# A change to a kernel

A Trainium2 kernel in raw Bass. Each change is traced through the code before it is run; then its result is given, and at the end why.

## The inputs

From the reference program:

~~~python
kernel_name = 'mk_decoder_postln_d1_seqx_r4_000eb5'
~~~

The reference program's inputs, by name, type and shape:

~~~text
x: float32 [1, 2048, 256]
ctx_1024: float32 [1, 1601, 256]
L0_attn_Wq: float32 [256, 512]
L0_attn_Wk: float32 [256, 512]
L0_attn_Wv: float32 [256, 512]
L0_attn_Wo: float32 [512, 256]
L0_attn_bo: float32 [256]
L0_xattn_Wq: float32 [256, 256]
L0_xattn_bq: float32 [256]
L0_xattn_Wk: float32 [256, 256]
L0_xattn_bk: float32 [256]
L0_xattn_Wv: float32 [256, 256]
L0_xattn_bv: float32 [256]
L0_xattn_Wo: float32 [256, 256]
L0_xattn_bo: float32 [256]
L0_ffn_gate_w: float32 [16, 256]
L0_ffn_w1: float32 [16, 128, 256]
L0_ffn_w3: float32 [16, 128, 256]
L0_ffn_w2: float32 [16, 256, 128]
L0_ffn_sw1: float32 [128, 256]
L0_ffn_sw3: float32 [128, 256]
L0_ffn_sw2: float32 [256, 128]
~~~

## The kernel

This version passes the check below. Parts that the changes do not touch are left out, as marked.

~~~python
from contextlib import ExitStack
import concourse.bass as bass
from concourse import mybir
F32 = mybir.dt.float32
BF16 = mybir.dt.bfloat16
F32R = mybir.dt.float32r
ALU = mybir.AluOpType
ACT = mybir.ActivationFunctionType
X = mybir.AxisListType.X
P = 128
SEQ, DIM = 2048, 256
KEYS = 1601
TILES = SEQ // P
CHUNK = 512
CHUNKS = SEQ // CHUNK
TPC = CHUNK // P
DK = DIM // P
S_HEADS, S_DH = 8, 64
S_HID = S_HEADS * S_DH
SF = S_HID // P
S_SCALE = S_DH ** -0.5
C_HEADS, C_DH = 16, 16
C_SCALE = C_DH ** -0.5
GROUP = 4
GROUPS = C_HEADS // GROUP
KT = -(-KEYS // P)
LASTK = KEYS - (KT - 1) * P
VW = P // GROUP
SPLIT = 6
LEVELS = 3
SROWS = SPLIT * C_DH
Q_LEVEL = (0, 0, 0, 1, 1, 2)
K_LEVEL = (0, 1, 2, 0, 1, 0)
PIECES = 4
PW = -(-KEYS // PIECES)
UNITS = TPC * GROUP * PIECES
SPLIT_STEPS = 6
LEAD = KT + 4
EXPERTS, HID, TOPK = 16, 128, 4
FFN = EXPERTS + 1
EW = 2 * DK * HID + DIM
W_SLOTS = 4
AHEAD = 3
GATE_FIRST = (CHUNKS - 1) * TPC
EPS = 1e-5
R3 = -(-(5 * 1024 + DK * KEYS + 3 * DK * DIM) // 8) * 8
def krows(kt):
    return P if kt < KT - 1 else LASTK
def piece(n):
    at = 0 if n == 0 else PW + (n - 1) * (PW - 1)
    return at, PW if n == 0 else PW - 1
assert sum(piece(n)[1] for n in range(PIECES)) == KEYS and LASTK > 0
def decoder_layer(nc, a, out):
    with ExitStack() as ctx:
        def sb(name, shape, dt=F32):
            return ctx.enter_context(nc.sbuf_tensor(name, shape, dt))
        def sem(name):
            return ctx.enter_context(nc.semaphore(name))
        kparts_d = nc.dram_tensor("kparts_d", (LEVELS, DIM, KEYS), BF16).ap()
        qparts_d = nc.dram_tensor("qparts_d", (LEVELS, DIM, SEQ), BF16).ap()
        psum = ctx.enter_context(nc.psum_tensor("psum", [P, 8 * CHUNK], F32))
        def bank(n, w=1):
            return psum[:, n * CHUNK:(n + w) * CHUNK]
        MAX_BANKS = (3, 6, 7)
        ST_BANKS = 3
# ... lines 66 to 104 left out
        def early(name, shape):
            return in_attention.enter_context(nc.sbuf_tensor(name, shape, F32))
# ... lines 107 to 111 left out
        KW = C_HEADS * KEYS // 2
# ... lines 113 to 115 left out
        def r2(at, n):
            return region2[:, at:at + n]
# ... lines 118 to 132 left out
        def r3(at, n, **k):
            return region3[:, at:at + n]
# ... lines 135 to 153 left out
        def sems(*names):
            return [sem(n) for n in names]
# ... lines 156 to 191 left out
        def units_until(step):
            return min(CHUNKS * GROUPS * UNITS, -(-UNITS * (step + 1 + LEAD) // KT))
        STEPS = CHUNKS * GROUPS * KT
# ... lines 195 to 214 left out
            def load_weights(e):
                slot = e % W_SLOTS
                if e >= W_SLOTS:
                    sp.wait_ge(w_lo_ready, e - W_SLOTS + 1)
                for n, name in enumerate(("w1T", "w3T")):
                    src = a[name][:, e, :] if e < EXPERTS else a["s" + name]
                    sp.dma_start(w_raw[:, slot, n * DK * HID:(n + 1) * DK * HID].rearrange("p (k n) -> p k n", k=DK),
                                 src.rearrange("(k p) n -> p k n", p=P)).then_inc(ld_w[slot], 16)
                sp.dma_start(w_raw[:, slot, 2 * DK * HID:EW],
                             a["w2T"][:, e, :] if e < EXPERTS else a["sw2T"]).then_inc(ld_w[slot], 16)
            def stack_queries(G):
                c, g = divmod(G, GROUPS)
                if G == 0:
                    sp.wait_ge(q_written, 16 * CHUNKS)
                if G >= 4:
                    sp.wait_ge(st_ready, GROUP * KT * (G - 3))
                for b in range(SPLIT):
                    sp.dma_start(
                        qstack[C_DH * b:C_DH * b + C_DH, g, :, :],
                        qparts_d[Q_LEVEL[b], g * GROUP * C_DH:(g + 1) * GROUP * C_DH,
                                 c * CHUNK:(c + 1) * CHUNK].rearrange("(h d) n -> d h n", d=C_DH)
                    ).then_inc(q_stacked[g], 16)
            def stack_max(G):
                sp.wait_ge(maxT_copied, G + 1)
                for k in range(LEVELS):
                    sp.dma_start(qstack[SROWS + k:SROWS + k + 1, G % GROUPS, :, :],
                                 maxT[GROUP * k:GROUP * k + GROUP, G % 2, :]).then_inc(max_stacked, 16)
            n = CHUNKS * GROUPS
            for G in range(n + 2):
                if G < n:
                    stack_queries(G)
                if G >= 2:
                    stack_max(G - 2)
                if G == 2:
                    sp.wait_ge(vc_ready, KT)
                    for e in range(W_SLOTS):
                        load_weights(e)
            for e in range(W_SLOTS, FFN):
                load_weights(e)
            for t in range(TILES):
                sp.wait_ge(out_ready, t + 1)
                sp.dma_start(out[t * P:(t + 1) * P, :], x_sb[:, t, :]).then_inc(out_written, 16)
            sp.wait_ge(out_written, 16 * TILES)
        @block.gpsimd
        def _(pool):
            n = [0]
            def link(ins):
                n[0] += 1
                ins.then_inc(pool_step, 1)
                pool.wait_ge(pool_step, n[0])
            pool.memset(context, 0.0).then_inc(zeros_ready, 1)
            link(pool.memset(ident[:, :], 0.0))
            link(pool.memset(half_neg[:, :], -0.5))
            link(pool.affine_select(out=ident[:, :], in_=ident[:, :], compare_op=ALU.not_equal, fill=1.0,
                                    base=0, pattern=[[-1, P]], channel_multiplier=1))
            pool.tensor_copy(ident_b[:, :], ident[:, :]).then_inc(consts_ready, 1)
            link(pool.memset(sel_f[:, :], 0.0))
            for part in range(2):
                link(pool.affine_select(out=sel_f[:, :], in_=sel_f[:, :], compare_op=ALU.not_equal, fill=1.0,
                                        base=-EXPERTS * part, pattern=[[-1, EXPERTS]], channel_multiplier=1))
            pool.tensor_copy(expert_sel[:, :], sel_f[:, :]).then_inc(sel_ready, 1)
            pool.memset(zero_gate[:, :, :], 0.0).then_inc(zero_ready, 1)
            pool.wait_ge(ld_x, 16)
            pool.wait_ge(ld_bias, 16 * 7)
            for t in range(TILES):
                pool.tensor_tensor(x_sb[:, t, :], x_sb[:, t, :], bo_row[:, :], ALU.add).then_inc(x_biased, 1)
            pool.wait_ge(ctx_ready, 1)
            link(pool.memset(vals, 0.0))
            pool.memset(vals[:, :, :, C_DH:C_DH + 1], 1.0).then_inc(zeros_ready, 1)
            pool.wait_ge(zeros_ready, 2)
            pool.memset(region1[SROWS:SROWS + LEVELS, 0:KW], 1.0 + 0x3F80 * 2.0 ** -23).then_inc(zeros_ready, 1)
            pool.wait_ge(zeros_ready, 3)
            def inverse_deviation(var, done, t, w):
                pool.wait_ge(var, t + 1)
                at = t % TPC if w == 1 else 0
                pool.tensor_tensor(rstd[:, at:at + w], var_eps[:, at:at + w], half_neg[:, 0:w],
                                   ALU.pow).then_inc(done, 1)
            def second_part_x2(c, k):
                pool.wait_ge(x2_hi_ready, DK * c + k + 1)
                part = (slice(None), k, slice(c * CHUNK, (c + 1) * CHUNK))
                pool.tensor_tensor(x2_lo[part], attnT[:, k, :], x2_hi[part].bitcast(F32),
                                   ALU.subtract).then_inc(x2_lo_ready, 1)
            def second_part_w(e):
                pool.wait_ge(w_hi_ready, e + 1)
                pool.tensor_tensor(w_lo[:, e, :], w_raw[:, e % W_SLOTS, :], w_hi[:, e, :].bitcast(F32),
                                   ALU.subtract).then_inc(w_lo_ready, 1)
            for t in range(TILES):
                inverse_deviation(b_var, b_rstd, t, 1)
            for t in range(TILES):
                pool.wait_ge(x1T_ready, t + 1)
                pool.tensor_tensor(x_sb[:, t, :], x_sb[:, t, :], boc_row[:, :], ALU.add).then_inc(x1_biased, 1)
            for c in range(CHUNKS - 1):
                inverse_deviation(c_var, c_rstd, c, TPC)
                for k in range(DK):
                    second_part_x2(c, k)
            for e in range(FFN):
                second_part_w(e)
                if e == 6:
                    inverse_deviation(c_var, c_rstd, CHUNKS - 1, TPC)
                if e in (8, 9):
                    second_part_x2(CHUNKS - 1, e - 8)
            for c in range(CHUNKS):
                inverse_deviation(d_var, d_rstd, c, TPC)
        @block.scalar
        def _(act):
            act.dma_start(wk_s, a["L0_attn_Wk"].rearrange("(k p) n -> p k n", p=P)).then_inc(ld_wk, 16)
            act.dma_start(x_sb[:, :, :], a["x"].rearrange("(t p) n -> p t n", p=P)).then_inc(ld_x, 16)
            act.dma_start(wo_s, a["L0_attn_Wo"].rearrange("(f p) n -> p f n", p=P)).then_inc(ld_wo, 16)
            act.dma_start(bo_row[:, :], a["L0_attn_bo"].rearrange("(a n) -> a n", a=1).broadcast_to([P, DIM])).then_inc(ld_bias, 16)
            act.dma_start(bv_row[:, :], a["L0_xattn_bv"].rearrange("(a n) -> a n", a=1).broadcast_to([P, DIM])).then_inc(ld_bias, 16)
            act.dma_start(boc_row[:, :], a["L0_xattn_bo"].rearrange("(a n) -> a n", a=1).broadcast_to([P, DIM])).then_inc(ld_bias, 16)
            act.dma_start(bq_c[:, :], a["bq2"]).then_inc(ld_bias, 16)
            act.dma_start(bk_c[:, :], a["bk2"]).then_inc(ld_bias, 16)
            for k in range(DK):
                act.dma_start(gate_wT[:, k, :], a["gateT"][k * P:(k + 1) * P, :]).then_inc(ld_bias, 16)
            for f in range(SF):
                act.wait_ge(kmax_ready, f + 1)
                act.activation(ekT[:, f, :], bank(4 * (f % 2), 4), ACT.Exp, bias=nkmax[:, f:f + 1],
                               accum_out=ksum[:, f:f + 1]).then_inc(k_exp, 1)
            for t in range(TILES):
                act.wait_ge(ekT_ready, t + 1)
                act.activation(ek[:, t, :], bank(4 + t % 2), ACT.Copy).then_inc(ek_copied, 1)
            act.wait_ge(ld_bias, 16 * 7)
            for f in range(DK):
                act.wait_ge(kc_ready, f + 1)
                act.activation(kf[:, f, :], psum[:, 4 * f * CHUNK:4 * f * CHUNK + KEYS], ACT.Identity,
                               bias=bk_c[:, f:f + 1]).then_inc(kc_copied, 1)
            for i in range(TILES + 13):
                if i < TILES:
                    act.wait_ge(q_centred, i + 1)
                    act.activation(qexp[:, i % 2, :], qexp[:, i % 2, :], ACT.Exp).then_inc(q_exp, 1)
                t = i - 2
                if 0 <= t < TILES:
                    act.wait_ge(qT_ready, t + 1)
                    if t >= 2:
                        act.wait_ge(y_ready, t - 1)
                    act.activation(qsT[:, t % 2, :], bank(2 + t % 2), ACT.Copy).then_inc(qT_copied, 1)
                t = i - 6
                if 0 <= t < TILES:
                    act.wait_ge(x1T_ready, t + 1)
                    act.activation(xT[:, :, t * P:(t + 1) * P],
                                   bank(5)[:, 0:DK * P].rearrange("p (k n) -> p k n", k=DK),
                                   ACT.Copy).then_inc(x1T_copied, 1)
                if (i - 11) % TPC == 0 and 0 <= (i - 11) // TPC < CHUNKS:
                    c = (i - 11) // TPC
                    act.wait_ge(qp_ready, c + 1)
                    if c >= 1:
                        act.wait_ge(q_split, c)
                    for f in range(DK):
                        act.activation(qf[:, f * CHUNK:(f + 1) * CHUNK], bank(6 + f), ACT.Identity,
                                       bias=bq_c[:, f:f + 1]).then_inc(qf_copied, 1)
            def copy_max(G):
                act.wait_ge(maxT_ready, G + 1)
                if G >= 2:
                    act.wait_ge(max_stacked, 16 * LEVELS * (G - 1))
                act.activation(maxT[:, G % 2, :], bank(5).bitcast(BF16)[0:LEVELS * GROUP, 0:CHUNK],
                               ACT.Copy).then_inc(maxT_copied, 1)
            def copy_num(G):
                act.wait_ge(pv_done, KT * (G + 1))
                if G >= 1:
                    act.wait_ge(den_ready, G)
                act.activation(numT[:, :], bank(4), ACT.Copy).then_inc(num_copied, 1)
            def copy_attnT(c, k):
                act.wait_ge(attnT_ready, DK * c + k + 1)
                if c >= 1:
                    act.wait_ge(logits_ready, c)
                    act.wait_ge(x2_lo_ready, DK * c)
                act.activation(attnT[:, k, :], bank(5), ACT.Copy).then_inc(attnT_copied, 1)
            def copy_x2T(c, k):
                act.wait_ge(x2T_ready, DK * c + k + 1)
                if k == 0:
                    act.wait_ge(co_ready, 2 * (c + 1))
                act.activation(attnT[:, k, :], bank(5), ACT.Copy).then_inc(x2T_copied, 1)
                act.wait_ge(x2T_copied, DK * c + k + 1)
                act.activation(x2_hi[:, k, c * CHUNK:(c + 1) * CHUNK], attnT[:, k, :], ACT.Copy).then_inc(x2_hi_ready, 1)
            def copy_logits(c):
                act.wait_ge(logits_ready, c + 1)
                act.activation(logits[:, TPC * c:TPC * (c + 1), :].rearrange("p t e -> p (t e)"),
                               bank(5)[:, 0:TPC * EXPERTS], ACT.Copy).then_inc(logits_copied, 1)
            def exp_gate(call, lo, hi):
                act.wait_ge(gate_centred, call)
                act.activation(gate_work[:, lo:hi, :], gate_work[:, lo:hi, :], ACT.Exp).then_inc(gate_exp, 1)
            def first_part_w(e):
                act.wait_ge(ld_w[e % W_SLOTS], 16 * 3 * (e // W_SLOTS + 1))
                act.activation(w_hi[:, e, :], w_raw[:, e % W_SLOTS, :], ACT.Copy).then_inc(w_hi_ready, 1)
            copy_max(0)
            for G in range(CHUNKS * GROUPS):
                c, g = divmod(G, GROUPS)
                for kt in range(KT):
                    s = KT * G + kt
                    r = krows(kt)
                    if s >= 3:
                        act.wait_ge(pv_done, s - 2)
                    for j in range(GROUP):
                        n = GROUP * s + j
                        act.wait_ge(st_ready, n + 1)
                        act.activation(prob[0:r, s % 3, j, :], bank(n % ST_BANKS)[0:r],
                                       ACT.Exp).then_inc(p_ready, 1)
                    if kt == 1 and G >= 1:
                        copy_num(G - 1)
                    if g == 0 and c >= 1 and kt in (4, 5):
                        copy_attnT(c - 1, kt - 4)
                    if g == 1 and c >= 1 and kt in (4, 5):
                        copy_x2T(c - 1, kt - 4)
                    if g == 1 and c >= 1 and kt == 7:
                        copy_logits(c - 1)
                    if G == CHUNKS * GROUPS - 1 and kt == 6:
                        exp_gate(1, 0, GATE_FIRST)
                    if kt == 11 and G + 1 < CHUNKS * GROUPS:
                        copy_max(G + 1)
            copy_num(CHUNKS * GROUPS - 1)
            act.wait_ge(pv_done, STEPS)
            for e in range(AHEAD):
                first_part_w(e)
            act.wait_ge(gate_turned, 1)
            act.activation(comb[0:2 * EXPERTS, 0:CHUNK], bank(3)[0:2 * EXPERTS], ACT.Copy).then_inc(comb_copied, 1)
            act.activation(comb[0:2 * EXPERTS, CHUNK:3 * CHUNK], bank(6, 2)[0:2 * EXPERTS],
                           ACT.Copy).then_inc(comb_copied, 1)
            def copy_ffn(c):
                act.wait_ge(act_done, FFN * (c + 1))
                if c == 0:
                    act.wait_ge(logits_ready, CHUNKS)
                    act.wait_ge(x2_lo_ready, DK * CHUNKS)
                else:
                    act.wait_ge(ffnN_ready, 2 * c)
                for d in range(DK):
                    act.activation(ffnT[:, d, :], bank(6 + d), ACT.Copy).then_inc(ffn_copied, 1)
            for i in range(CHUNKS * FFN):
                c, e = divmod(i, FFN)
                if e < EXPERTS:
                    act.wait_ge(blend_ready, EXPERTS * c + e + 1)
                    if i >= 1:
                        act.wait_ge(weighted_ready, i)
                    act.activation(blend_s[:, :], bank(4), ACT.Copy, scale=0.5).then_inc(blend_copied, 1)
                act.wait_ge(h_ready, i + 1)
                if i >= 2:
                    act.wait_ge(h_read, i - 1)
                act.activation(tanh_h[:, i % 2, :], bank(2 * (i % 2)), ACT.Tanh, scale=0.5).then_inc(tanh_ready, 1)
                if c == 0 and e + AHEAD < FFN:
                    first_part_w(e + AHEAD)
                act.wait_ge(act_ready, i + 1)
                if i >= 2:
                    act.wait_ge(act_done, i - 1)
                    act.wait_ge(act_lo_ready, i - 1)
                act.activation(act_hi[:, i % 2, :], act_h[:, i % 2, :], ACT.Copy).then_inc(act_hi_ready, 1)
                if c >= 1 and e == 0:
                    copy_ffn(c - 1)
                if i in (1, 2):
                    copy_attnT(CHUNKS - 1, i - 1)
                if i in (6, 7):
                    copy_x2T(CHUNKS - 1, i - 6)
                if i == 8:
                    copy_logits(CHUNKS - 1)
                if i == 9:
                    exp_gate(2, GATE_FIRST, TILES)
                if i == 12:
                    act.wait_ge(gate_turned, 2)
                    act.activation(comb[0:2 * EXPERTS, 3 * CHUNK:SEQ], bank(5)[0:2 * EXPERTS],
                                   ACT.Copy).then_inc(comb_copied, 1)
            copy_ffn(CHUNKS - 1)
        @block.tensor
        def _(pe):
            pe.wait_ge(ld_wk, 16)
            pe.wait_ge(ld_xT, 16)
            for f in range(SF):
                if f >= 2:
                    pe.wait_ge(k_exp, f - 1)
                for n in range(SEQ // CHUNK):
                    for k in range(DK):
                        mm = pe.matmul(bank(4 * (f % 2) + n), wk_s[:, k, f * P:(f + 1) * P],
                                       xT[:, k, n * CHUNK:(n + 1) * CHUNK], start=(k == 0), stop=(k == DK - 1))
                mm.then_inc(kT_ready, 1)
            pe.wait_ge(ld_wv, 16)
            pe.wait_ge(consts_ready, 1)
            pe.wait_ge(k_exp, 3)
            for t in range(TILES + 1):
                if t < TILES:
                    if t >= 4:
                        pe.wait_ge(v_copied, t - 3)
                    for k in range(DK):
                        mm = pe.matmul(bank(t % 4), xT[:, k, t * P:(t + 1) * P], wv_s[:, k, :],
                                       start=(k == 0), stop=(k == DK - 1))
                    mm.then_inc(v_ready, 1)
                if t >= 1:
                    u = t - 1
                    pe.wait_ge(k_exp, 4)
                    if u >= 2:
                        pe.wait_ge(ek_copied, u - 1)
                    for f in range(SF):
                        mm = pe.transpose(bank(4 + u % 2)[:, f * P:(f + 1) * P], ekT[:, f, u * P:(u + 1) * P],
                                          ident[:, :])
                    mm.then_inc(ekT_ready, 1)
            pe.wait_ge(v_copied, TILES)
            pe.wait_ge(ek_copied, TILES)
            for f in range(SF):
                for t in range(TILES):
                    mm = pe.matmul(bank(6)[:, f * P:(f + 1) * P], v_s[:, t, f * P:(f + 1) * P],
                                   ek[:, t, f * P:(f + 1) * P], start=(t == 0), stop=(t == TILES - 1))
            mm.then_inc(ctx_ready, 1)
            pe.wait_ge(ld_ctx, 16)
            pe.wait_ge(ld_cw, 16 * 3)
            for f in range(DK):
                if f == 1:
                    pe.wait_ge(fold_copied, 1)
                for n in range(0, KEYS, CHUNK):
                    w = min(CHUNK, KEYS - n)
                    for k in range(DK):
                        mm = pe.matmul(bank(4 * f + n // CHUNK)[:, 0:w], wk_c[:, k, f * P:(f + 1) * P],
                                       ctxT[:, k, n:n + w], start=(k == 0), stop=(k == DK - 1))
                mm.then_inc(kc_ready, 1)
                if f == 0:
                    pe.wait_ge(ctx_copied, 2)
                    pe.wait_ge(ld_wo, 16)
                    for j in range(SF):
                        mm = pe.matmul(bank(4 + j // 2)[:, (j % 2) * DIM:(j % 2 + 1) * DIM], context[:, j, :],
                                       wo_s[:, j, :], start=True, stop=True)
                    mm.then_inc(fold_ready, 1)
            pe.wait_ge(ld_wq, 16)
            pe.wait_ge(kc_copied, 2)
            for i in range(TILES + 13):
                if i < TILES:
                    if i >= 2:
                        pe.wait_ge(q_centred, i - 1)
                    for k in range(DK):
                        mm = pe.matmul(bank(i % 2), xT[:, k, i * P:(i + 1) * P], wq_s[:, k, :],
                                       start=(k == 0), stop=(k == DK - 1))
                    mm.then_inc(q_ready, 1)
                t = i - 2
                if 0 <= t < TILES:
                    pe.wait_ge(qn_ready, t + 1)
                    if t >= 2:
                        pe.wait_ge(qT_copied, t - 1)
                    for f in range(SF):
                        mm = pe.transpose(bank(2 + t % 2)[:, f * P:(f + 1) * P],
                                          qnorm[:, t % 2, f * P:(f + 1) * P], ident[:, :])
                    mm.then_inc(qT_ready, 1)
                t = i - 3
                if 0 <= t < TILES:
                    pe.wait_ge(qT_copied, t + 1)
                    if t >= 1:
                        pe.wait_ge(y_read, t)
                    for f in range(SF):
                        mm = pe.matmul(bank(4)[:, 0:DIM], qsT[:, t % 2, f * P:(f + 1) * P], fold[:, f, :],
                                       start=(f == 0), stop=(f == SF - 1))
                    mm.then_inc(y_ready, 1)
                t = i - 6
                if 0 <= t < TILES:
                    pe.wait_ge(x1_ready, t + 1)
                    if t >= 1:
                        pe.wait_ge(x1T_copied, t)
                    for k in range(DK):
                        mm = pe.transpose(bank(5)[:, k * P:(k + 1) * P], x_sb[:, t, k * P:(k + 1) * P], ident[:, :])
                    mm.then_inc(x1T_ready, 1)
                if (i - 10) % TPC == 0 and 0 <= (i - 10) // TPC < CHUNKS:
                    c = (i - 10) // TPC
                    pe.wait_ge(x1T_copied, TPC * (c + 1))
                    if c >= 1:
                        pe.wait_ge(qf_copied, DK * c)
                    for f in range(DK):
                        for k in range(DK):
                            mm = pe.matmul(bank(6 + f), wq_c[:, k, f * P:(f + 1) * P],
                                           xT[:, k, c * CHUNK:(c + 1) * CHUNK], start=(k == 0), stop=(k == DK - 1))
                    mm.then_inc(qp_ready, 1)
            pe.wait_ge(q_centred, TILES)
            pe.wait_ge(qT_copied, TILES)
            for t in range(KT):
                r = krows(t)
                if t >= 4:
                    pe.wait_ge(vc_copied, t - 3)
                for k in range(DK):
                    mm = pe.matmul(bank(t % 4)[0:r, 0:DIM], ctxT[:, k, t * P:t * P + r], wv_c[:, k, :],
                                   start=(k == 0), stop=(k == DK - 1))
                mm.then_inc(vc_ready, 1)
            def max_unit(u):
                G, v = divmod(u, UNITS)
                qt, rest = divmod(v, GROUP * PIECES)
                j, n = divmod(rest, PIECES)
                g = G % GROUPS
                at, w = piece(n)
                if v == 0:
                    pe.wait_ge(q_stacked[g], 16 * SPLIT * (G // GROUPS + 1))
                if u >= len(MAX_BANKS):
                    pe.wait_ge(max_read, u - len(MAX_BANKS) + 1)
                pe.matmul(bank(MAX_BANKS[u % len(MAX_BANKS)])[:, 0:w], qstack[0:SROWS, g, j, qt * P:(qt + 1) * P],
                          kstack[0:SROWS, g * GROUP + j, at:at + w], start=True, stop=True).then_inc(max_scores, 1)
            def turn_max(G):
                pe.wait_ge(max_split, G + 1)
                if G >= 1:
                    pe.wait_ge(maxT_copied, G)
                for t in range(TPC):
                    mm = pe.transpose(bank(5).bitcast(BF16)[0:LEVELS * GROUP, t * P:(t + 1) * P],
                                      mlev[:, t, :, :].rearrange("p k h -> p (k h)"), ident_b[:, :])
                mm.then_inc(maxT_ready, 1)
            def scores(s, j):
                G, kt = divmod(s, KT)
                g, r = G % GROUPS, krows(kt)
                n = GROUP * s + j
                if kt == 0 and j == 0:
                    pe.wait_ge(max_stacked, 16 * LEVELS * (G + 1))
                if n >= ST_BANKS:
                    pe.wait_ge(p_ready, n - ST_BANKS + 1)
                pe.matmul(bank(n % ST_BANKS)[0:r], kstack[0:SROWS + LEVELS, g * GROUP + j, kt * P:kt * P + r],
                          qstack[0:SROWS + LEVELS, g, j, :], start=True, stop=True).then_inc(st_ready, 1)
            def weigh(s):
                G, kt = divmod(s, KT)
                g, r = G % GROUPS, krows(kt)
                pe.wait_ge(p_ready, GROUP * (s + 1))
                if kt == 0 and G >= 1:
                    pe.wait_ge(num_copied, G)
                for j in range(GROUP):
                    mm = pe.matmul(bank(4)[VW * j:VW * (j + 1)], vals[0:r, kt, g * GROUP + j, :],
                                   prob[0:r, s % 3, j, :], start=(kt == 0), stop=(kt == KT - 1))
                mm.then_inc(pv_done, 1)
            def turn_num(G):
                pe.wait_ge(num_copied, G + 1)
                if G + 1 < CHUNKS * GROUPS:
                    pe.wait_ge(maxT_copied, G + 2)
                else:
                    pe.wait_ge(attn_ready, G)
                for t in range(TPC):
                    mm = pe.transpose(bank(5)[:, t * P:(t + 1) * P], numT[:, t * P:(t + 1) * P], ident[:, :])
                mm.then_inc(den_ready, 1)
            def turn_attn(c, k):
                pe.wait_ge(attn_ready, GROUPS * (c + 1))
                if k >= 1:
                    pe.wait_ge(attnT_copied, DK * c + k)
                for t in range(TPC):
                    mm = pe.transpose(bank(5)[:, t * P:(t + 1) * P],
                                      attn[:, t, 2 * k:2 * k + 2, :, :].rearrange("p g h d -> p (g h d)"), ident[:, :])
                mm.then_inc(attnT_ready, 1)
            def out_proj(c, half):
                n = 2 * c + half
                pe.wait_ge(attnT_copied, DK * (c + 1))
                if half == 1:
                    pe.wait_ge(co_read, n)
                if n == 0:
                    pe.wait_ge(ld_woc, 16)
                for q in range(2):
                    t = 2 * half + q
                    for k in range(DK):
                        mm = pe.matmul(bank(5)[:, q * DIM:(q + 1) * DIM], attnT[:, k, t * P:(t + 1) * P],
                                       wo_c[:, k, :], start=(k == 0), stop=(k == DK - 1))
                mm.then_inc(co_ready, 1)
            def turn_x2(c, k):
                pe.wait_ge(x2_ready, TPC * (c + 1))
                if k == 0 and c + 1 < CHUNKS:
                    pe.wait_ge(attn_ready, GROUPS * (c + 1) + 1)
                if k >= 1:
                    pe.wait_ge(x2T_copied, DK * c + k)
                for t in range(TPC):
                    mm = pe.transpose(bank(5)[:, t * P:(t + 1) * P],
                                      x_sb[:, TPC * c + t, k * P:(k + 1) * P], ident[:, :])
                mm.then_inc(x2T_ready, 1)
            def gate_logits(c):
                pe.wait_ge(x2T_copied, DK * (c + 1))
                if c == 0:
                    pe.wait_ge(ld_bias, 16 * 7)
                for t in range(TPC):
                    for k in range(DK):
                        mm = pe.matmul(bank(5)[:, t * EXPERTS:(t + 1) * EXPERTS], attnT[:, k, t * P:(t + 1) * P],
                                       gate_wT[:, k, :], start=(k == 0), stop=(k == DK - 1))
                mm.then_inc(logits_ready, 1)
            def turn_gate(call, lo, hi, banks):
                pe.wait_ge(gate_ready, call)
                for t in range(lo, hi):
                    n = t - lo
                    mm = pe.transpose(bank(banks[n // TPC])[0:2 * EXPERTS, n % TPC * P:(n % TPC + 1) * P],
                                      gate_parts[:, t, :, :].bitcast(F32).rearrange("p a e -> p (a e)"), ident[:, :])
                mm.then_inc(gate_turned, 1)
            pe.wait_ge(qf_copied, DK * CHUNKS)
            pe.wait_ge(vc_copied, KT)
            pe.wait_ge(k_stacked, 16 * SPLIT)
            pe.wait_ge(zeros_ready, 3)
            for u in range(units_until(-1)):
                max_unit(u)
            turn_max(0)
            for s in range(STEPS):
                G, kt = divmod(s, KT)
                c, g = divmod(G, GROUPS)
                units = list(range(units_until(s - 1), units_until(s)))
                for pr in range(2):
                    for u in units[pr:pr + 1]:
                        max_unit(u)
                    scores(s, 2 * pr)
                    scores(s, 2 * pr + 1)
                for u in units[2:3]:
                    max_unit(u)
                if s >= 1:
                    weigh(s - 1)
                for u in units[3:]:
                    max_unit(u)
                if kt == 2 and G >= 1:
                    turn_num(G - 1)
                if g == 0 and c >= 1:
                    if kt in (4, 5):
                        turn_attn(c - 1, kt - 4)
                    if kt in (6, 7):
                        out_proj(c - 1, kt - 6)
                if g == 1 and c >= 1 and kt in (4, 5):
                    turn_x2(c - 1, kt - 4)
                if g == 1 and c >= 1 and kt == 6:
                    gate_logits(c - 1)
                if kt == 10 and G + 1 < CHUNKS * GROUPS:
                    if g == 0 and c >= 1:
                        pe.wait_ge(co_read, 2 * c)
                    elif g == 1 and c >= 1:
                        pe.wait_ge(logits_copied, c)
                    elif G >= 1:
                        pe.wait_ge(attn_ready, G)
                    turn_max(G + 1)
            weigh(STEPS - 1)
            turn_gate(1, 0, GATE_FIRST, MAX_BANKS)
            pe.wait_ge(sel_ready, 1)
            def blend(i):
                c, e = divmod(i, FFN)
                if e == 0:
                    pe.wait_ge(comb_copied, 3 if c == CHUNKS - 1 else 2)
                if i == 0:
                    pe.wait_ge(num_copied, CHUNKS * GROUPS)
                elif e < EXPERTS:
                    pe.wait_ge(blend_copied, EXPERTS * c + e)
                if e < EXPERTS:
                    pe.matmul(bank(4), expert_sel[0:2 * EXPERTS, e:e + 1].broadcast_to([2 * EXPERTS, P]),
                              comb[0:2 * EXPERTS, c * CHUNK:(c + 1) * CHUNK],
                              start=True, stop=True).then_inc(blend_ready, 1)
            def hidden(i):
                c, e = divmod(i, FFN)
                if i >= 2:
                    pe.wait_ge(h_read, i - 1)
                if c == 0:
                    pe.wait_ge(w_lo_ready, e + 1)
                if e == 0:
                    pe.wait_ge(x2_lo_ready, DK * (c + 1))
                for b in range(2):
                    for k in range(DK):
                        col = slice((b * DK + k) * HID, (b * DK + k + 1) * HID)
                        tok = (slice(None), k, slice(c * CHUNK, (c + 1) * CHUNK))
                        out_bank = bank(2 * (i % 2) + b)
                        pe.matmul(out_bank, w_hi[:, e, col], x2_hi[tok], start=(k == 0), stop=False)
                        pe.matmul(out_bank, w_hi[:, e, col], x2_lo[tok], start=False, stop=False)
                        mm = pe.matmul(out_bank, w_lo[:, e, col], x2_hi[tok], start=False, stop=(k == DK - 1))
                mm.then_inc(h_ready, 1)
            def second(i):
                c, e = divmod(i, FFN)
                if e == 0 and c >= 1:
                    pe.wait_ge(ffn_copied, DK * c)
                pe.wait_ge(act_hi_ready, i + 1)
                cols = [slice(2 * DK * HID + d * P, 2 * DK * HID + (d + 1) * P) for d in range(DK)]
                for d in range(DK):
                    pe.matmul(bank(6 + d), w_hi[:, e, cols[d]], act_hi[:, i % 2, :], start=(e == 0), stop=False)
                    pe.matmul(bank(6 + d), w_lo[:, e, cols[d]], act_hi[:, i % 2, :], start=False, stop=False)
                pe.wait_ge(act_lo_ready, i + 1)
                for d in range(DK):
                    mm = pe.matmul(bank(6 + d), w_hi[:, e, cols[d]], act_lo[:, i % 2, :],
                                   start=False, stop=(e == FFN - 1))
                mm.then_inc(act_done, 1)
            def turn_ffn(c, half):
                n = 2 * c + half
                pe.wait_ge(ffn_copied, DK * (c + 1))
                if n >= 1:
                    pe.wait_ge(ffnN_read, n)
                else:
                    pe.wait_ge(comb_copied, 3)
                for q in range(2):
                    t = 2 * half + q
                    for d in range(DK):
                        mm = pe.transpose(bank(5)[:, q * DIM + d * P:q * DIM + (d + 1) * P],
                                          ffnT[:, d, t * P:(t + 1) * P], ident[:, :])
                mm.then_inc(ffnN_ready, 1)
            for i in range(CHUNKS * FFN + 1):
                c, e = divmod(i, FFN)
                if i < CHUNKS * FFN:
                    blend(i)
                    hidden(i)
                if i >= 1:
                    second(i - 1)
                if i == 0:
                    turn_num(CHUNKS * GROUPS - 1)
                if i in (1, 2):
                    turn_attn(CHUNKS - 1, i - 1)
                if i in (3, 4):
                    out_proj(CHUNKS - 1, i - 3)
                if i in (6, 7):
                    turn_x2(CHUNKS - 1, i - 6)
                if i == 8:
                    gate_logits(CHUNKS - 1)
                if i == 12:
                    turn_gate(2, GATE_FIRST, TILES, (5,))
                if c >= 1 and c < CHUNKS and e in (2, 4):
                    turn_ffn(c - 1, e // 2 - 1)
            for half in range(2):
                turn_ffn(CHUNKS - 1, half)
        @block.vector
        def _(dve):
            n = [0]
            def link(ins):
                n[0] += 1
                ins.then_inc(vec_step, 1)
                dve.wait_ge(vec_step, n[0])
            for f in range(SF):
                dve.wait_ge(kT_ready, f + 1)
                dve.tensor_reduce(nkmax[:, f:f + 1], bank(4 * (f % 2), 4), X, ALU.max, negate=True).then_inc(kmax_ready, 1)
            for t in range(TILES):
                dve.wait_ge(v_ready, t + 1)
                dve.tensor_copy(v_s[:, t, :], bank(t % 4)).then_inc(v_copied, 1)
            dve.wait_ge(k_exp, SF)
            link(dve.reciprocal(krec[:, :], ksum[:, :]))
            dve.wait_ge(ctx_ready, 1)
            dve.wait_ge(zeros_ready, 1)
            for half in (0, S_DH):
                dve.tensor_copy(context[half:half + S_DH, :, half:half + S_DH],
                                bank(6)[half:half + S_DH, :].rearrange("p (f n) -> p f n", f=SF)
                                [:, :, half:half + S_DH]).then_inc(ctx_copied, 1)
            dve.wait_ge(fold_ready, 1)
            for j in range(SF):
                ins = dve.tensor_scalar(fold[:, j, :], bank(4 + j // 2)[:, (j % 2) * DIM:(j % 2 + 1) * DIM],
                                        krec[:, j:j + 1], S_SCALE, ALU.mult, ALU.mult)
            ins.then_inc(fold_copied, 1)
            for f in range(DK):
                dve.wait_ge(kc_copied, f + 1)
                link(dve.tensor_scalar(kf[:, f, :], kf[:, f, :], C_SCALE, None, ALU.mult))
                link(dve.tensor_copy(kpart[:, 0, f, :], kf[:, f, :]))
                link(dve.tensor_tensor(kres, kf[:, f, :], kpart[:, 0, f, :], ALU.subtract))
                link(dve.tensor_copy(kpart[:, 1, f, :], kres))
                link(dve.tensor_tensor(kres, kres, kpart[:, 1, f, :], ALU.subtract))
                ins = dve.tensor_copy(kpart[:, 2, f, :], kres)
                if f == DK - 1:
                    ins.then_inc(k_split, 1)
                else:
                    link(ins)
            dve.wait_ge(k_written, 16 * LEVELS)
            def norm_stats(r, at, last, signal):
                link(dve.bn_stats(stats[:, at, :], r))
                link(dve.bn_aggr(meanvar[:, at, :], stats[:, at, :]))
            qmax = [small[:, 32 * b:32 * b + S_HEADS] for b in range(2)]
            qsum = [small[:, 32 * b + 8:32 * b + 8 + S_HEADS] for b in range(2)]
            qrec = [small[:, 32 * b + 16:32 * b + 16 + S_HEADS] for b in range(2)]
            def heads(ap):
                return ap.rearrange("p (h d) -> p h d", h=S_HEADS)
            def spread(ap):
                return ap.rearrange("p (h o) -> p h o", o=1).broadcast_to([P, S_HEADS, S_DH])
            for i in range(TILES + 13):
                t = i - 4
                if 0 <= t < TILES:
                    dve.wait_ge(y_ready, t + 1)
                    dve.wait_ge(x_biased, t + 1)
                    if t >= 2:
                        dve.wait_ge(x1_ready, t - 1)
                    dve.tensor_tensor(resid[:, t % 2, :], bank(4)[:, 0:DIM], x_sb[:, t, :], ALU.add).then_inc(y_read, 1)
                    dve.wait_ge(y_read, t + 1)
                    norm_stats(resid[:, t % 2, :], t % TPC, None, None)
                    dve.tensor_scalar(var_eps[:, t % TPC:t % TPC + 1], meanvar[:, t % TPC, 1:2], EPS, None,
                                      ALU.add).then_inc(b_var, 1)
                t = i - 5
                if 0 <= t < TILES:
                    dve.wait_ge(b_rstd, t + 1)
                    dve.tensor_scalar(x_sb[:, t, :], resid[:, t % 2, :], meanvar[:, t % TPC, 0:1],
                                      rstd[:, t % TPC:t % TPC + 1], ALU.subtract, ALU.mult).then_inc(x1_ready, 1)
                if i < TILES:
                    dve.wait_ge(q_ready, i + 1)
                    if i >= 2:
                        dve.wait_ge(q_centred, i - 1)
                        dve.wait_ge(qn_ready, i - 1)
                    link(dve.tensor_reduce(qmax[i % 2], heads(bank(i % 2)), X, ALU.max))
                    dve.tensor_tensor(heads(qexp[:, i % 2, :]), heads(bank(i % 2)), spread(qmax[i % 2]),
# ... lines 880 to 908 left out
            def read_max(u):
                w = piece(u % PIECES)[1]
                dve.wait_ge(max_scores, u + 1)
                v = u % UNITS
                dve.tensor_reduce(mpart[:, u // UNITS % 2, v // PIECES, v % PIECES:v % PIECES + 1], bank(MAX_BANKS[u % len(MAX_BANKS)])[:, 0:w], X,
                                  ALU.max).then_inc(max_read, 1)
# ... lines 915 to 935 left out
            def divide(G):
                dve.wait_ge(den_ready, G + 1)
                num = bank(5).rearrange("p (t h w) -> p t h w", t=TPC, h=GROUP)
                link(dve.reciprocal(den_rec[:, :, :, :], num[:, :, :, C_DH:C_DH + 1]))
                if G >= GROUPS:
                    dve.wait_ge(attnT_ready, DK * (G // GROUPS))
                dve.tensor_tensor(attn[:, :, G % GROUPS, :, :], num[:, :, :, 0:C_DH],
                                  den_rec[:, :, :, :].broadcast_to([P, TPC, GROUP, C_DH]),
                                  ALU.mult).then_inc(attn_ready, 1)
            def add_residual(c, half, ready, read):
                k = 2 * c + half
                dve.wait_ge(ready, k + 1)
                at = TPC * c + 2 * half
                dve.tensor_tensor(x_sb[:, at:at + 2, :], bank(5).rearrange("p (t n) -> p t n", t=2),
                                  x_sb[:, at:at + 2, :], ALU.add).then_inc(read, 1)
                dve.wait_ge(read, k + 1)
                for q in range(2):
                    norm_stats(x_sb[:, at + q, :], 2 * half + q, None, None)
            def normalise(c, rsig, done):
                dve.wait_ge(rsig, c + 1)
                for t in range(TPC):
                    dve.tensor_scalar(x_sb[:, TPC * c + t, :], x_sb[:, TPC * c + t, :], meanvar[:, t, 0:1],
                                      rstd[:, t:t + 1], ALU.subtract, ALU.mult).then_inc(done, 1)
            def add_eps(sig):
                dve.tensor_scalar(var_eps[:, :], meanvar[:, :, 1], EPS, None, ALU.add).then_inc(sig, 1)
# ... lines 961 to 982 left out
            def reads(lo, hi, tail_chunk=None, tail_at=0):
                for u in range(lo, hi):
                    read_max(u)
                    if tail_chunk is not None and tail_at + u - lo < 11 + TPC:
                        chunk_tail(tail_chunk, tail_at + u - lo)
                    if u >= UNITS and u % UNITS < SPLIT_STEPS:
                        split_max(u // UNITS - 1, u % UNITS)
                    if u == CHUNKS * GROUPS * UNITS - 1:
                        for step in range(SPLIT_STEPS):
                            split_max(u // UNITS, step)
            def wide(ap, n):
                return ap.rearrange("p (t o) -> p t o", o=1).broadcast_to([P, n, EXPERTS])
            def gate_softmax(call, lo, hi):
                n = hi - lo
                one, work, p = small[:, 0:n], gate_work[:, lo:hi, :], probs[:, lo:hi, :]
                dve.wait_ge(logits_copied, hi // TPC)
                link(dve.tensor_reduce(one, logits[:, lo:hi, :], X, ALU.max))
                dve.tensor_tensor(work, logits[:, lo:hi, :], wide(one, n), ALU.subtract).then_inc(gate_centred, 1)
                dve.wait_ge(gate_exp, call)
                link(dve.tensor_reduce(one, work, X, ALU.add))
                link(dve.reciprocal(one, one))
                link(dve.tensor_tensor(p, work, wide(one, n), ALU.mult))
# ... lines 1005 to 1008 left out
                def flat(ap):
                    return ap.rearrange("p t e -> p (t e)")
# ... lines 1011 to 1101 left out
    def arr(x):
        return np.ascontiguousarray(x)
# ... lines 1104 to 1116 left out
def kernel(**inputs):
# ... lines 1118 to 1123 left out
    aps = {k: nc.dram_tensor(f"in_{k}", v.shape, mybir.dt.from_np(v.dtype), kind="ExternalInput").ap()
           for k, v in given.items()}
    out = nc.dram_tensor("out_dram", (SEQ, DIM), F32, kind="ExternalOutput").ap()
# ... lines 1127 to 1130 left out
~~~

## The check

Each version is built for the chip and then run in the instruction-level simulator with its race detector on. The run must end, and the outputs must be finite and agree with the reference within bounds. A version can fail by a data race, a semaphore race, a deadlock, NaN or inf, wrong values, a read of memory that it has not written, or a refusal by the build. The simulator fills memory that was never written with NaN and refuses most reads of bytes that still belong to an earlier tile.

## Change 1, to the kernel above

~~~diff
--- before.py
+++ after.py
@@ -405,13 +405,13 @@
                     r = krows(kt)
                     if s >= 3:
                         act.wait_ge(pv_done, s - 2)
+                    if kt == 1 and G >= 1:
+                        copy_num(G - 1)
                     for j in range(GROUP):
                         n = GROUP * s + j
                         act.wait_ge(st_ready, n + 1)
                         act.activation(prob[0:r, s % 3, j, :], bank(n % ST_BANKS)[0:r],
                                        ACT.Exp).then_inc(p_ready, 1)
-                    if kt == 1 and G >= 1:
-                        copy_num(G - 1)
                     if g == 0 and c >= 1 and kt in (4, 5):
                         copy_attnT(c - 1, kt - 4)
                     if g == 1 and c >= 1 and kt in (4, 5):
@@ -692,15 +692,18 @@
                 G, kt = divmod(s, KT)
                 c, g = divmod(G, GROUPS)
                 units = list(range(units_until(s - 1), units_until(s)))
-                for pr in range(2):
-                    for u in units[pr:pr + 1]:
-                        max_unit(u)
-                    scores(s, 2 * pr)
-                    scores(s, 2 * pr + 1)
+                for u in units[0:1]:
+                    max_unit(u)
+                scores(s, 0)
+                scores(s, 1)
+                for u in units[1:2]:
+                    max_unit(u)
+                scores(s, 2)
                 for u in units[2:3]:
                     max_unit(u)
                 if s >= 1:
                     weigh(s - 1)
+                scores(s, 3)
                 for u in units[3:]:
                     max_unit(u)
                 if kt == 2 and G >= 1:
~~~

### Trace

1. The hunks.
- Hunk 1 (ScalarE): `copy_num(G - 1)` at `kt == 1` moves from after the four Exp activations of step s to before them. It touches `numT`, `bank(4)`, `pv_done`, `den_ready`, `num_copied`, and it now stands ahead of the `st_ready` waits and the `p_ready` increments.
- Hunk 2 (TensorE): the order becomes unit 0, scores 0 and 1, unit 1, score 2, unit 2, `weigh(s - 1)`, score 3, remaining units. Only `scores(s, 3)` really moves: from before unit 2 and `weigh(s - 1)` to after them. It touches banks 0 to 2, bank 4, `prob`, `st_ready`, `p_ready`, `pv_done`, `num_copied`.

2. Constants. KT = ceil(1601/128) = 13, GROUP = 4, STEPS = 16·13 = 208, UNITS = 4·4·4 = 64, ST_BANKS = 3. `scores(s, j)` has n = 4s + j, writes `bank(n % 3)`, waits `p_ready >= n - 2` and increments `st_ready`. `weigh(s)` waits `p_ready >= 4(s + 1)`, and at `kt == 0 and G >= 1` also `num_copied >= G`. `copy_num(G)` waits `pv_done >= KT * (G + 1)`, and for G ≥ 1 `den_ready >= G`.

3. Ordinary steps: can `weigh(s - 1)` ahead of `scores(s, 3)` block? It needs `p_ready >= 4s`, that is the Exp of n = 4s - 1, whose score was issued in TensorE step s - 1. At s = 1: scores n = 4, 5, 6 wait for p_ready 2, 3, 4; `weigh(0)` waits for 4; score n = 7 waits for 5, which needs the Exp of n = 4, already fed. ScalarE's `act.wait_ge(pv_done, s - 2)` at s = 3 needs `weigh(0)`, issued in TensorE step 1. At s = 207: `weigh(206)` needs p_ready 828, score n = 831 needs 829, and the final `weigh(207)` needs 832. All are met in turn.

4. The step with both moves, s = 14 (G = 1, kt = 1). ScalarE waits `pv_done >= 12`, then runs `copy_num(0)`, which waits `pv_done >= 13`. The 13th increment comes from `weigh(12)`, issued in TensorE step 13. Does `weigh(12)` depend on ScalarE step 14? It needs p_ready 52, given by ScalarE step 12. Before it stand scores n = 52, 53, 54, which wait for p_ready 50, 51, 52 and, at `kt == 0 and j == 0`, for `max_stacked >= 16·3·2`, whose chain runs through `copy_max(1)` at step 11. None lies behind ScalarE step 14. ScalarE step 13 needs st_ready 56, from score n = 55 after `weigh(12)`; that score waits for p_ready 53 only. So `copy_num(0)` runs and `num_copied` reaches 1.

5. TensorE step 14: scores n = 56, 57, 58 wait for p_ready 54, 55, 56, all from ScalarE step 13. `weigh(13)` has kt = 0, G = 1, and waits for p_ready 56 and `num_copied >= 1`, which step 4 delivers without any score of step 14. Then n = 59 waits for p_ready 57, the Exp of n = 56, which follows `copy_num(0)`. Had `copy_num` stayed after the Exps, it would have needed st_ready 60, behind `weigh(13)`, a cycle; the first hunk removes exactly that edge.

6. The `den_ready` wait, s = 27 (G = 2, kt = 1): `copy_num(1)` waits `pv_done >= 26` (`weigh(25)`, TensorE step 26) and `den_ready >= 1`. `turn_num(0)` increments it at s = 15 (`kt == 2 and G >= 1`), twelve steps earlier. The last case, s = 196 (G = 15): `copy_num(14)` needs pv_done 195 (`weigh(194)`, step 195) and den_ready 14 (`turn_num(13)`, step 184). Both precede. `copy_num(15)` after the loop is untouched.

7. Bank 4 and `numT`. Is the ScalarE read of `bank(4)` ordered on both sides? It follows the last accumulating matmul through `pv_done >= KT * (G + 1)`, and the next `start=(kt == 0)` write waits `pe.wait_ge(num_copied, G)`. The overwrite of `numT` waits `den_ready >= G`, attached to the last transpose that reads it; `turn_num` reads after `pe.wait_ge(num_copied, G + 1)`. These waits live inside the functions and move with them. The Trainium skill's page "PSUM — Partial Sum Buffer" warns that two engines on one bank and quadrant at once collide; these waits keep ScalarE and TensorE apart on bank 4. The new ScalarE neighbours are Exps on banks 0 to 2 and `prob`, disjoint from `numT`.

8. Banks 0 to 2 and counts. Scores are still issued in order n = 4s, …, 4s + 3, each incrementing on its own matmul. The Trainium skill's page "TensorE: Matmul & The Clock Gate" states that matmuls start and end in program order, so `st_ready >= n + 1` still names score n. Reuse of `bank(n % 3)` keeps `pe.wait_ge(p_ready, n - ST_BANKS + 1)`. The matmul of n = 59 writes bank 2 after the Exp of n = 56 read it. Placing score 3 between two `weigh` groups does not disturb accumulation, since its `start=True` concerns banks 0 to 2, not bank 4.

9. `prob` slots. The Exp of step s writes `prob[.., s % 3, ..]`, last read by `weigh(s - 3)`, whose increment is number s - 2; `act.wait_ge(pv_done, s - 2)` stays at the head of the step. `weigh(s - 1)` reads slot (s - 1) % 3 after p_ready 4s.

10. Could score 3 have carried a wait that later work relied on? Before, unit 2 and `weigh(s - 1)` followed the wait p_ready ≥ 4s + 1; now they follow p_ready ≥ 4s. `max_unit` writes banks 3, 6, 7 under its own `max_read` and `q_stacked` waits, and `weigh` holds its own waits. `stack_queries` waits `st_ready >= GROUP * KT * (G - 3)`, a count whose meaning step 8 preserves. For G = 4 that is 52, the last score of group 0, step 12. The first unit of group 4 is u = 256; `units_until(s)` = ceil(64(s + 18)/13) passes 256 at s = 35, far later, so unit 2 ahead of score 3 never waits on it.

11. VectorE. Unit 2 waits `max_read >= u - 2`, from `read_max`, which waits only on `max_scores`. Other VectorE work between the reads (`split_max`, `chunk_tail`, the call site of `divide`) is partly left out and is not guessed at. The printed VectorE lines wait on none of `st_ready`, `p_ready`, `pv_done` or `num_copied`. They do wait on `den_ready`, `attnT_ready` and similar, produced after the score block in each TensorE step, an order relative to the units that the diff leaves as it was. ScalarE signals that VectorE uses come after the Exps of their step and needed score 3 and unit order as follows: such a signal of step s now also needs unit 2 of step s, but the TensorE turns feeding those copies (`turn_attn`, `turn_x2`, `gate_logits`) already stood after all units of their step. No new cycle appears there. `copy_max` at kt = 11 feeds TensorE and the SP queue.

12. Forecast. No operand, shape or allocation changes, so the build has nothing new to refuse. The one cycle that the TensorE reorder could open, `weigh(13)` on `num_copied` against score n = 59, is closed by the earlier `copy_num`. The riskiest access is the earlier read of `bank(4)` in `copy_num`, closed by `act.wait_ge(pv_done, KT * (G + 1))` and `pe.wait_ge(num_copied, G)`. A small chance of a hang through the omitted VectorE lines remains. The version should pass.

Verdict before the run: it passes the check (chance of passing: 91 in 100).

### Result

The version passed the check.

## Why change 1 passed

A near version deadlocked:

~~~text
DeadlockException: Deadlock detected!
simulate(): machine quiescent with 68 timeline(s) still parked — deadlock:
  core 0 I-11803: parked on SemWait { wait: SyncWait { sync_type: semaphore, id: 152, ant_name: Some("max_scores"), wait_mode: sem_ge_imm, wait_value: Some(157), wait_reg: None }, receive_overhead_ns: 7 }
  core 0 I-133: parked on SemWait { wait: SyncWait { sync_type: semaphore, id: 156, ant_name: Some("maxT_copied"), wait_mode: sem_ge_imm, wait_value: Some(3), wait_reg: None }, receive_overhead_ns: 0 }
[cut]
~~~

From that version to this one:

~~~diff
--- before.py
+++ after.py
@@ -406,4 +406,6 @@
                     if s >= 3:
                         act.wait_ge(pv_done, s - 2)
+                    if kt == 1 and G >= 1:
+                        copy_num(G - 1)
                     for j in range(GROUP):
                         n = GROUP * s + j
@@ -411,6 +413,4 @@
                         act.activation(prob[0:r, s % 3, j, :], bank(n % ST_BANKS)[0:r],
                                        ACT.Exp).then_inc(p_ready, 1)
-                    if kt == 1 and G >= 1:
-                        copy_num(G - 1)
                     if g == 0 and c >= 1 and kt in (4, 5):
                         copy_attnT(c - 1, kt - 4)
~~~

The weak place is step s = 14 (G = 1, kt = 1). TensorE issues `weigh(13)` before `scores(14, 3)`, and `weigh` holds `pe.wait_ge(num_copied, G)`.

In the near version `copy_num(0)` stands after the four Exps. ScalarE stops at `act.wait_ge(st_ready, n + 1)` for n = 59, value 60, a score issued behind `weigh(13)`. Each engine waits for the other. The rule comes from the code: a wait holds back what follows it in the same stream. In the starting kernel the late `copy_num` was safe because all four scores preceded `weigh(s - 1)`.

The cut message shows two bystanders. Step 14 has units 153 to 157 (`units_until` gives 153 and 158). Units 153 to 155 precede `weigh(13)`, so `max_scores` stops at 156. I-11803, waiting for 157, is likely `read_max(156)`. I-133, waiting for `maxT_copied` 3, is likely `stack_max(2)`, fed by `copy_max(2)` at step 24.

With `copy_num(G - 1)` ahead of the Exps, it needs `pv_done >= 13` from `weigh(12)` in step 13, and for later groups a `den_ready` count given twelve steps earlier. Its waits move with it, so `bank(4)` and `numT` stay ordered. A chip run: not run.

The trace in hindsight. Steps 4 and 5 decided it: they ran s = 14 by hand, found `weigh(13)` waiting on `num_copied`, and named the cycle through `st_ready` 60 that the earlier `copy_num` removes. The near version's stall at `max_scores` 157 falls at that step.



Step 11 rested on left-out VectorE lines (`split_max`, `chunk_tail`, the call site of `divide`). Its argument from the turns does not cover `copy_logits`: that copy runs at `kt == 7` and now needs unit 2 of that step, while `gate_logits` stands at `kt == 6`. Step 4's chain to `max_stacked` also passes through the left-out `split_max`. The pass settles step 12's doubt about a hang through those lines, for the simulator only.

To carry over. When a producer is moved behind a wait in one engine's stream, find who increments that wait's semaphore and check that this instruction does not stand after a wait for the moved producer. Run the check at the first group boundary, where a conditional wait such as `num_copied` first applies.
